# A change to a kernel

A Trainium2 kernel in raw Bass. Each change is traced through the code before it is run; then its result is given, and at the end why.

## The inputs

The reference program's inputs, by name, type and shape:

~~~text
x: float32 [1, 1024, 128]
ctx_768: float32 [1, 6404, 96]
L0_xattn_Wq: float32 [128, 128]
L0_xattn_bq: float32 [128]
L0_xattn_Wk: float32 [96, 128]
L0_xattn_bk: float32 [128]
L0_xattn_Wv: float32 [96, 128]
L0_xattn_bv: float32 [128]
L0_xattn_Wo: float32 [128, 128]
L0_xattn_bo: float32 [128]
L0_ffn_Wp: float32 [128, 128]
L0_ffn_sim_matrix: float32 [8, 128]
L0_ffn_temperature: float32 []
L0_ffn_W1: float32 [8, 128, 512]
L0_ffn_b1: float32 [8, 512]
L0_ffn_W2: float32 [8, 512, 128]
L0_ffn_b2: float32 [8, 128]
L1_xattn_Wq: float32 [128, 1024]
L1_xattn_Wk: float32 [96, 1024]
L1_xattn_Wv: float32 [96, 1024]
L1_xattn_Wo: float32 [1024, 128]
L1_xattn_bo: float32 [128]
L1_ffn_kernel: bfloat16 [128, 128]
L1_ffn_input_scale: float32 [1]
L1_ffn_kernel_scale: float32 [1]
L1_ffn_bias: bfloat16 [128]
L2_xattn_Wq: float32 [128, 128]
L2_xattn_bq: float32 [128]
L2_xattn_Wk: float32 [96, 128]
L2_xattn_bk: float32 [128]
L2_xattn_Wv: float32 [96, 128]
L2_xattn_bv: float32 [128]
L2_xattn_Wo: float32 [128, 128]
L2_xattn_bo: float32 [128]
L2_ffn_gamma: float32 [128]
L2_ffn_beta: float32 [128]
L2_ffn_Wr: float32 [128, 8]
L2_ffn_br: float32 [8]
L2_ffn_W1: float32 [8, 128, 512]
L2_ffn_b1: float32 [8, 512]
L2_ffn_W2: float32 [8, 512, 128]
L2_ffn_b2: float32 [8, 128]
L3_xattn_Wq: float32 [128, 128]
L3_xattn_Wk: float32 [128, 96]
L3_xattn_Wv: float32 [128, 96]
L3_xattn_Wo: float32 [128, 128]
L3_ffn_gate_w: float32 [16, 128]
L3_ffn_expert_bias: float32 [16]
L3_ffn_w_gate: float32 [16, 128, 128]
L3_ffn_w_up: float32 [16, 128, 128]
L3_ffn_w_down: float32 [16, 128, 128]
L3_ffn_shared_gate_w: float32 [128, 128]
L3_ffn_shared_up_w: float32 [128, 128]
L3_ffn_shared_down_w: float32 [128, 128]
~~~

## The kernel

This version passes the check below. Parts that the changes do not touch are left out, as marked.

~~~python
from contextlib import ExitStack
import concourse.bass as bass
from concourse import mybir
F32 = mybir.dt.float32
F32R = mybir.dt.float32r
I32 = mybir.dt.int32
BF16 = mybir.dt.bfloat16
ACT = mybir.ActivationFunctionType
ALU = mybir.AluOpType
AX = mybir.AxisListType
P = 128
D = 128
C = 96
T = 1024
NT = T // P
HT = 512
S = 6404
SF = S // P
# ... lines 19 to 26 left out
E8 = 8
F = 512
NF = F // P
# ... lines 30 to 34 left out
NP = H // 2
# ... lines 36 to 40 left out
CLIP = 1e4 * HD8 ** 0.5
HUGE = 3e38
# ... lines 43 to 45 left out
VW = 64
# ... lines 47 to 90 left out
KWHEN = {5: ((0, 0), (0, 1), (0, 2), (0, 3)), 9: ((1, 0), (1, 1)), 10: ((1, 2), (1, 3))}
NSPLIT = 5
QSTORE = 6
# ... lines 94 to 99 stand in the diff
FROM1 = 41
INVERSE1 = {8 + 4 * k: k for k in range(8)}
SCALED1 = {22: 0, 38: 1}
# ... lines 103 to 106 left out
NCOLS = 19
# ... lines 108 to 111 left out
TRIPLES = {2: 1, 3: 0, 4: 1, 5: 0}
TURNED = {CENTRED: 2, CENTRED + 1: 1}
# ... lines 114 to 130 left out
FINISH_A = dict(moved=1, lengths=2, reciprocal=4, spread=5, weighted=7, output=8, residual=10, mean=11, centred=13, squares=13,
                variance=15, root=16, inverse=18, spread8=19, normal=21, scores=22, gates=23, choice=25, turned=42, shares=44)
FINISH_B = dict(moved=0, lengths=0, reciprocal=1, spread=1, weighted=2, output=2, residual=3, mean=3, centred=4, squares=4,
                variance=5, root=5, inverse=7, spread8=7, normal=8, scores=8, gates=8, choice=9, turned=13, shares=14)
# ... lines 135 to 138 left out
def build_program(nc, a):
    ctx = ExitStack()
    with ctx:
        at = {}
        def sb(name, shape, dt=F32):
            at[name] = (nc.sbuf_base + 31) // 32 * 32
            return ctx.enter_context(nc.sbuf_tensor(name, shape, dt))
# ... lines 146 to 149 left out
        ps = ctx.enter_context(nc.psum_tensor("ps", [P, 8, HT], F32))
        xT = sb("xT", [P, 2, HT])
        work = sb("work", [P, 4, 2, HT])
        z, t1, t2, t3 = (work[:, n] for n in range(4))
# ... lines 154 to 170 left out
        z8 = sb("z8", [P, 2, HT], BF16)
# ... lines 172 to 174 left out
        b1c = sb("b1c", [P, 2, E8 * NF])
        rb1 = sb("rb1", [P, 2, E8 * NF])
        b2c = sb("b2c", [P, 2, E8])
        brow = sb("brow", [P, E8])
        ebrow = sb("ebrow", [P, E16])
        ident = sb("ident", [P, P])
        ones = sb("ones", [P, P])
        ones_b = sb("ones_b", [P, P], BF16)
        mean_d = sb("mean_d", [P, P])
# ... lines 184 to 189 stand in the diff
        peak = sb("peak", [P, 2 * NC + 6])
        bnd = sb("bnd", [P, 8])
# ... lines 192 to 197 left out
        cpeak = sb("cpeak", [P, 2])
# ... lines 199 to 201 left out
        qo = kbf[:, 0:NP * T].rearrange("p (m h n) -> p m h n", m=NP, h=2)
# ... lines 203 to 227 left out
        BQ0, BO0, BQ2, BO2, BO1, GAM, BET, TEMP, SIN, SK, EPS, MODE = range(12)
# ... lines 229 to 231 left out
        wqk1 = vbuf[:, 0:2 * T].rearrange("p (m n) -> p m n", m=2)
# ... lines 233 to 281 left out
        def col(n):
            return cols[:, n:n + 1]
# ... lines 284 to 311 left out
        def since(name, count):
            return begun_at[name] + count
# ... lines 314 to 348 stand in the diff
                pe.matmul(ps[:, 2, 0:2 * P].rearrange("p (a n) -> p a n", a=2), mean_d[:, :],
                          ident[:, :].unsqueeze(1).to_broadcast([P, 2, P]), start=True, stop=True)
            def fill_gap7():
                pe.matmul(ps[:, 7, 0:2 * P].rearrange("p (a n) -> p a n", a=2), mean_d[:, :],
                          ident[:, :].unsqueeze(1).to_broadcast([P, 2, P]), start=True, stop=True)
            def layernorm(k):
                ln_mean(k)
                fill_gap()
                ln_var(k)
                ln_spread(k)
# ... lines 359 to 431 left out
            def key_norms(n, c):
                bank, at = norm_place(n, c)
# ... lines 434 to 486 left out
            def attention8(n, layer):
# ... lines 488 to 493 left out
                def projections1(g, half, jobs):
                    w = [w64[:, 2 * half + m, :] for m in range(2)]
                    bank = ps[:, 7 - half, :]
                    for m, c, p0, p1 in jobs:
# ... lines 498 to 508 left out
                        if m == 0:
# ... lines 510 to 512 left out
                            for at, k0, k1 in runs:
                                for j in range(G):
                                    cut = slice(32 * j, 32 * j + 32)
                                    mm = pe.matmul(bank[cut, at:at + k1 - k0], w[0][:, cut], ctxT[:, c0 + k0:c0 + k1], start=True, stop=True)
                        else:
                            for u in range(p0, p1, P):
                                for j in range(G):
                                    cut = slice(32 * j, 32 * j + 32)
# ... lines 521 to 529 left out
                def covariance(t):
                    pe.wait_ge(s["ccent_ready"], min(3, t // PIECE + 1) if t < SF else 4)
                    k = P if t < SF else TAIL
                    for j in range(C // 32):
                        cut = slice(32 * j, 32 * j + 32)
# ... lines 535 to 537 left out
                def values3(gh, c, p0, p1):
# ... lines 539 to 544 left out
                    for u in range(p0, p1, P):
                        for j in range(G):
                            cut = slice(32 * j, 32 * j + 32)
# ... lines 548 to 551 left out
                def keys_spread(g, c, p0, p1, bank):
                    c0, wd = CHUNKS[c]
                    p1 = min(p1, wd)
                    for j in range(G):
                        cut = slice(32 * j, 32 * j + 32)
# ... lines 557 to 559 left out
                def first_job(k, p0, p1):
# ... lines 561 to 571 left out
                    elif kind == "v":
                        t0, m = VG[c]
                        for u in range(p0 // P, min(p1 // P, m)):
                            for j in range(G):
                                cut = slice(32 * j, 32 * j + 32)
# ... lines 577 to 580 left out
                    else:
                        for j in range(G):
                            cut = slice(32 * j, 32 * j + 32)
# ... lines 584 to 639 left out
                def qk_tail(gh):
                    bank = (4 * SF + 2 * TURNED.get(gh, 0)) % (2 * RING)
# ... lines 642 to 645 left out
                def qk_triple(gh, u):
                    bank = (TRIPLES[gh] + u) % 2 * 3
# ... lines 648 to 714 left out
                def previous_sums(gh):
# ... lines 716 to 718 left out
                    for j in range(G):
                        cut = slice(32 * j, 32 * j + 32)
# ... lines 721 to 926 left out
            def experts8(m):
                def expert(i, u):
# ... lines 929 to 957 left out
                    mm.then_inc(s["eo_ready"], 1)
# ... lines 959 to 970 left out
            pe.wait_ge(s["x_ready"], half_of(0, 1))
# ... lines 972 to 979 left out
            layernorm(1)
            for h in range(2):
                pe.wait_ge(s["z_ready"], half_of(1, h))
# ... lines 983 to 987 left out
            for t in range(NT):
                pe.matmul(ps[:, 6, t * E16:t * E16 + E8], tok(t1, t), wT[:, 5, 0:E8], start=True, stop=True)
# ... lines 990 to 1006 stand in the diff
                pe.wait_ge(s["b1_prod"], p + 1)
                for h in range(2):
# ... lines 1009 to 1017 left out
                mm.then_inc(s["b1_sum"], 1)
            for p in range(NP):
# ... lines 1020 to 1025 stand in the diff
                    pair_squares(p - 1)
                if p >= 2:
                    pair_sums(p - 2)
# ... lines 1029 to 1035 stand in the diff
            def scores1(n, i, b, odd, both=False):
                t, h = i // 2, i % 2
                slot = n % RING1
                halves = range(2) if both else (h,)
                for k, (keys, queries) in enumerate(((k_high, q_high), (k_high, q_low), (k_low, q_high))):
                    for m in halves:
                        at = (t % 4) * P + (HD64 * m if both else 0)
                        for e in range(2):
                            head = slice(HD64 * e, HD64 * (e + 1))
# ... lines 1045 to 1135 left out
            def float8():
                pe.wait_ge(s["f8_ready"], 1)
                for h in range(2):
                    pe.matmul(ps[:, h, :], kernel8q[:, :], z8[:, h, :], start=True, stop=True).then_inc(s["f8_done"], 1)
# ... lines 1140 to 1161 left out
            ln_spread(4)
# ... lines 1163 to 1169 left out
            values8(1, 2, 1)
            spread_bound2()
# ... lines 1172 to 1187 stand in the diff
                mm = pe.matmul(ps[:, 6, t * E16:t * E16 + E8], tok(z, t), wr2[:, :], start=True, stop=True)
            mm.then_inc(s["g_proj"], 1)
            pe.wait_ge(s["gram_copied"], 4)
            experts8(1)
            keep_busy(3, 2)
            layernorm(7)
            pe.wait_ge(s["cov_copied"], 1)
            pe.wait_ge(s["gram_copied"], 4)
            for h in range(2):
                pe.wait_ge(s["z_ready"], half_of(7, h))
                pe.matmul(ps[:, h, :], wT[:, 0, :], z[:, h, :], start=True, stop=True).then_inc(s["q3_proj"], 1)
            keep_busy(1, 7)
            pe.wait_ge(s["q3_ready"], 2)
            for t in range(NT):
# ... lines 1202 to 1208 stand in the diff
            pe.wait_ge(s["q3_ready"], 3)
            pe.matmul(ps[:, 3, 0:1], ones[:, :], stat[:, 8:9], start=True, stop=True).then_inc(s["q3_proj"], 1)
            pe.matmul(ps[:, 5, :], cov[:, :], z[:, 1, :], start=True, stop=True).then_inc(s["q3_proj"], 1)
            pe.wait_ge(s["bound_in"], 3)
            pe.matmul(ps[:, 0, 0:P], bnd[:, 6:7].to_broadcast([P, P]), ident[:, :], start=True, stop=True).then_inc(s["bound_out"], 1)
            keep_busy(1, 7)
            pe.wait_ge(s["q3_ready"], 4)
            pe.matmul(ps[:, 3, 1:2], ones[:, :], stat[:, 1:2], start=True, stop=True).then_inc(s["q3_proj"], 1)
            keep_busy(3, 7)
            def scores3(bank, h, t):
# ... lines 1219 to 1241 left out
            def lengths_spread3(h):
                pe.wait_ge(s["rec_ready"], SUMS[3] + 1 + h)
                for t in range(4 * h, 4 * h + 4):
                    mm = pe.matmul(ps[:, 5, t % 4 * P:(t % 4 + 1) * P], ccol[:, 1, t:t + 1].to_broadcast([P, P]), ident[:, :],
                                   start=True, stop=True)
                mm.then_inc(s["den8"], 1)
            def output3(h):
                pe.wait_ge(s["o_done"], SUMS[3] + 3 + h)
                pe.matmul(ps[:, 3, :], wT[:, 2, :], t1[:, h, :], start=True, stop=True).then_inc(s["wo_ready"], 1)
            def mean8(h):
# ... lines 1252 to 1258 stand in the diff
            def spread8(h):
                pe.wait_ge(s["ln_rec"], half_of(8, h))
                for t in range(4 * h, 4 * h + 4):
                    mm = pe.matmul(ps[:, 5, t % 4 * P:(t % 4 + 1) * P], ccol[:, 1, t:t + 1].to_broadcast([P, P]), ident[:, :],
                                   start=True, stop=True)
                mm.then_inc(s["ln_spread"], 1)
            def gate_scores(h):
                pe.wait_ge(s["z_ready"], half_of(8, h))
# ... lines 1267 to 1349 left out
            def turn_out(h):
                pe.wait_ge(s["x_ready"], half_of(8, h))
# ... lines 1352 to 1372 left out
        def _(act):
            def load_table(k, func):
# ... lines 1375 to 1381 stand in the diff
                    act.wait_ge(s["ln_var"], half_of(k, h))
                    act.activation(ccol[:, 0, 4 * h:4 * h + 4], ps[:, var_bank[h], 0:4 * VW].rearrange("p (t w) -> p t w", w=VW)[:, :, 0],
                                   ACT.Sqrt, bias=col(EPS)).then_inc(s["ln_std"], 1)
            def layernorm(k):
                ln_sq(k)
                ln_std(k)
            def queries8():
                act.wait_ge(s["q_proj"], 1)
                act.activation(t1, ps[:, 0:2, :], ACT.Identity, bias=col(BQ0)).then_inc(s["q_split"], 1)
                act.activation(qs[:, 0, :].rearrange("p (h n) -> p h n", h=2).bitcast(F32R), ps[:, 0:2, :], ACT.Identity,
                               bias=col(BQ0)).then_inc(s["q_split"], 1)
                act.wait_ge(s["q_split"], 1)
                act.activation(t2b, t1, ACT.Square, scale=SHRINK).then_inc(s["norm_qsq"], 1)
            def values8(layer, c):
                t0, m = VG[c]
                act.wait_ge(s["v_proj"], CHUNKED[layer] + c + 1)
                act.activation(vx[:, t0:t0 + m, :, 0:HD8],
                               ps[:, 4 + c % 2, 0:m * P].rearrange("p (t h w) -> p t h w", t=m, h=H),
                               ACT.Copy).then_inc(s["v_copied"], 1)
            def keys8(between):
                for c in range(NC):
# ... lines 1403 to 1409 left out
                    act.activation(ksplit[c % NSPLIT][:, 0:wd].bitcast(F32R), ps[:, 6 + c % 2, 0:wd], ACT.Copy).then_inc(s["k_high"], 1)
# ... lines 1411 to 1429 left out
            def exps8_triples(gh, layer):
                flat = probs[:, :, :].rearrange("p r n -> p (r n)")
                def triple(i, v, last):
                    bank = (TRIPLES[gh] + v) % 2 * 3
# ... lines 1434 to 1439 left out
            def exps8_loop(layer, ready, base, triples=False):
# ... lines 1441 to 1445 left out
                for gh in range(2 * NG):
# ... lines 1447 to 1460 left out
                    act.wait_ge(s["av_done"], SF + (gh * ST + TILES[layer] + 1))
                    act.wait_ge(s[ready], gh * (2 * ST) + 2 * ST + base)
# ... lines 1463 to 1469 stand in the diff
                act.activation(ccol[:, 0, 4 * h:4 * h + 4],
                               ps[:, 3, 4 * h * VW:4 * (h + 1) * VW].rearrange("p (t w) -> p t w", w=VW)[:, :, 0],
                               ACT.Sqrt, bias=col(EPS)).then_inc(s["ln_std"], 1)
# ... lines 1473 to 1476 left out
            def finish3(h, at, func):
# ... lines 1478 to 1487 left out
                if CUT_AT[h][0] == at:
                    act.wait_ge(s["z_ready"], half_of(8, h))
                    act.activation(z_cut[h][0], z[:, h, :], ACT.Copy).then_inc(s["z_parts"], 1)
            def turned_copied(n):
                act.wait_ge(s["wt_turned"], n + 1)
                into = turned16[:, 0:3 * E16, :].rearrange("p (m e) n -> p m e n", m=3)[:, :, n - 1, :] if n else turned16[:, 3 * E16:, :]
                act.activation(into, ps[:, 4, 0:3 * P].rearrange("p (m n) -> p m n", m=3), ACT.Copy).then_inc(s["wt_copied"], 1)
            def hidden8(m, e, f):
                n = e + E8 * m
                act.wait_ge(s["h_ready"], n * NF + f + 1)
                if f == 0 and m:
                    act.wait_ge(s["eo_ready"], n + 2)
                act.activation(hid[:, f, :, :], ps[:, 2 * (f % 2):2 * (f % 2) + 2, :], ACT.Relu if m else ACT.Gelu,
                               bias=b1c[:, m, e * NF + f:e * NF + f + 1]).then_inc(s["hid_ready"], 1)
            def share_copied8(n, h):
# ... lines 1503 to 1505 left out
                act.activation(t3[:, h, :], ps[:, 6, :], ACT.Copy).then_inc(s["cb_copied"], 1)
            def hidden_high(e, f):
                act.wait_ge(s["hid_ready"], e * NF + f + 3)
                act.activation(hid_high[f], hid[:, f, :, :], ACT.Copy).then_inc(s["hid_high"], 1)
# ... lines 1510 to 1551 left out
            for g in range(1, NVG, 2):
                t0, m = VG[g]
                if g == 9:
                    act.wait_ge(s["sim_ready"], 1)
                    act.activation(stat[0:E8, 3:4], stat[0:E8, 2:3], ACT.Sqrt).then_inc(s["sim_root"], 1)
# ... lines 1557 to 1566 left out
            for h in range(2):
                act.wait_ge(s["z_ready"], half_of(1, h))
                act.activation(z_high[0][:, h, :], z[:, h, :], ACT.Copy).then_inc(s["z_parts"], 1)
            act.wait_ge(s["in_cols"], 16 * NCOLS)
# ... lines 1571 to 1579 left out
            act.activation(route[:, 0, 0:NT], ps[:, 6, 0:NT * E16].rearrange("p (t e) -> p t e", t=NT)[:, :, E8],
                           ACT.Sqrt).then_inc(s["route_act"], 1)
            load_table(2, ACT.Exp)
            act.wait_ge(s["route_in"], 1)
            act.activation(route[:, 2, 0:NT * E8], route[:, 1, 0:NT * E8], ACT.Exp).then_inc(s["route_act"], 1)
            load_table(1, ACT.Gelu)
            experts0()
            load_table(5, ACT.Sqrt)
            layernorm(2)
            act.wait_ge(s["gram_ready"], 1)
            for e in range(2):
                rows = slice(HD64 * e, HD64 * (e + 1))
                act.activation(gram[rows, :, rows],
                               ps[rows, 6:8, :].rearrange("p a (m n) -> p (a m) n", n=P)[:, :, rows], ACT.Copy)\
# ... lines 1594 to 1604 stand in the diff
                unit = p * PU + i
                b = u % BANKS1
                if p is not first_pair or u >= BUF1:
# ... lines 1608 to 1645 left out
            act.activation(t2b, ps[:, 0:2, :], ACT.Square, bias=col(BQ2)).then_inc(s["norm_qsq"], 1)
            act.wait_ge(s["q_proj"], 3)
            act.activation(klo[:, 1, HT:2 * HT], ps[:, 3, :], ACT.Identity, bias=bqs[:, 0:1])
            act.activation(klo[:, 0, HT:2 * HT].bitcast(F32R), ps[:, 3, :], ACT.Identity, scale=lane[:, 3:4], bias=bqs[:, 1:2])\
                .then_inc(s["k_high"], 1)
            act.activation(t1, ps[:, 0:2, :], ACT.Identity, bias=col(BQ2)).then_inc(s["k_high"], 1)
            for c in range(VEARLY):
                values8(2, c)
            load_table(3, ACT.Exp)
# ... lines 1655 to 1665 stand in the diff
                act.activation(z_high[1][:, h, :], z[:, h, :], ACT.Copy).then_inc(s["z_parts"], 1)
            act.wait_ge(s["route_in"], 2)
            act.activation(route[:, 2, 0:NT * E8], route[:, 1, 0:NT * E8], ACT.Exp).then_inc(s["route_act"], 1)
            load_table(5, ACT.Relu)
            experts8(1)
            load_table(5, ACT.Sqrt)
            layernorm(7)
            def query_high(h):
                act.activation(q_first[0:C, h, :], z[0:C, h, :], ACT.Copy).then_inc(s["part_high"], 1)
            def query_kept(h):
                act.wait_ge(s["part_high"], NC + h + 1)
                act.activation(q_second[C:P, h, :], q_first[0:32, h, :].bitcast(F32), ACT.Copy).then_inc(s["part_kept"], 1)
                for row in (32, 64):
                    act.activation(q_third[row - 32:row, h, :], q_first[row:row + 32, h, :].bitcast(F32), ACT.Copy).then_inc(s["part_kept"], 1)
            def query_rest(h):
                act.wait_ge(s["part_rest"], 4 * NC + 3 * h + 1)
                act.activation(q_first[C:P, h, :], q_second[0:32, h, :].bitcast(F32), ACT.Copy).then_inc(s["part_kept"], 1)
# ... lines 1683 to 1685 left out
            act.activation(t3b, z, ACT.Square).then_inc(s["b1_copied"], 1)
# ... lines 1687 to 1689 left out
            act.activation(stat[:, 11:12], ps[:, 3, 1:2], ACT.Sqrt, scale=1.0 / T, bias=col(EPS)).then_inc(s["sim_root"], 1)
# ... lines 1691 to 1746 left out
        def _(pool):
# ... lines 1748 to 1892 left out
            def first_parts(m, e, landed):
# ... lines 1894 to 1898 left out
                pool.tensor_tensor(w_low[m][u], whole, w_high[m][u].bitcast(F32), ALU.subtract).then_inc(s["w1_parts"], 1)
            def second_parts0(e):
# ... lines 1901 to 1905 left out
                pool.tensor_tensor(w2_low[u], whole, w2_high[u].bitcast(F32), ALU.subtract).then_inc(s["w2_parts"], 1)
# ... lines 1907 to 1917 left out
            def key_parts1(n):
                wd = width1(0, n % NC)
                whole, high = k_low[n % RING1][:, 0:wd], k_high[n % RING1][:, 0:wd]
                pool.wait_ge(s[f"kv_in{n % NLOAD}"], 32 * (n // NLOAD + 1))
                pool.tensor_copy(high, whole.bitcast(F32)).then_inc(s["k1_parts"], 1)
# ... lines 1923 to 1929 stand in the diff
                    pool.tensor_copy(q_high[p % 2][h], qo[:, p, h, :]).then_inc(s["q_copied"], 1)
                    pool.wait_ge(s["q_copied"], 2 * (p * 2 + h) + 1)
                    pool.tensor_tensor(q_low[p % 2][h], qo[:, p, h, :], q_high[p % 2][h].bitcast(F32), ALU.subtract)\
                        .then_inc(s["q_copied"], 1)
            def parts1(times):
                for n in range(EARLY, times * NP * NC):
                    key_parts1(n)
                    p, c = divmod(n - (times - 1) * NC, times * NC)
# ... lines 1938 to 1943 stand in the diff
            query_parts1(1, range(2))
            with pool.If(mode1 < 1):
# ... lines 1946 to 1951 left out
            def weight_parts16(n):
# ... lines 1953 to 1959 left out
                pool.tensor_tensor(cut16[n][:, 1], maps16[n], cut16[n][:, 0].bitcast(F32), ALU.subtract).then_inc(s["w1_parts"], 1)
# ... lines 1961 to 1963 left out
        def _(dve):
            steps = [0]
            def then(ins):
                steps[0] += 1
# ... lines 1968 to 1991 stand in the diff
                ln_out(k)
            def best(sc, E, K):
                shape = [P, NT, E, E]
                at = 4 * T
                cmp = flat[:, at:at + NT * E * E].rearrange("p (t e f) -> p t e f", t=NT, e=E)
                eq = flat[:, at + NT * E * E:at + 2 * NT * E * E].rearrange("p (t e f) -> p t e f", t=NT, e=E)
                other = sc.unsqueeze(2).to_broadcast(shape)
                own = sc.unsqueeze(3).to_broadcast(shape)
                earlier = before[:, 0:E, 0:E].unsqueeze(1).to_broadcast(shape)
# ... lines 2001 to 2057 left out
            def shift(layer, count, unit, scores, largest, least, mode):
                sub = s[f"shift_sub{layer}"]
                def subtract():
# ... lines 2061 to 2079 left out
                dve.tensor_copy(xT[:, h, :], ps[:, h, :]).then_inc(s["x_ready"], 1)
# ... lines 2081 to 2134 left out
            def key_norms(n, q):
                bank, at = norm_place(n, 4 * q)
# ... lines 2137 to 2170 left out
            def attention8(n, layer, bo):
# ... lines 2172 to 2238 left out
                def shifts8(p):
# ... lines 2240 to 2246 left out
                    def subtract():
                        dve.wait_ge(s["scores_ready"], unit + UNITS[layer] + 2)
                        dve.wait_ge(s[f"max_known{layer}"], p * 2 + 2)
                        for j in range(G):
                            band = slice(32 * j, 32 * j + 32)
                            ins = dve.scalar_tensor_tensor(out=scores[band], in0=scores[band], scalar=-CLIP if layer == 0 else -HUGE,
# ... lines 2253 to 2342 left out
            def weighted_last(m, bias, op0):
                n = E8 * m + E8 - 1
                for h in range(2):
                    ins = dve.scalar_tensor_tensor(out=t1[:, h, :], in0=ps[:, 4 + h, :], scalar=bias, in1=t3[:, h, :],
# ... lines 2347 to 2352 left out
                    dve.tensor_tensor(xT[:, h, :], xT[:, h, :], t1[:, h, :], ALU.add).then_inc(s["x_ready"], 1)
# ... lines 2354 to 2376 left out
            def experts8(m):
                for i in range(E8 // 2):
                    for u in range(2):
# ... lines 2380 to 2397 left out
                        else:
# ... lines 2399 to 2401 left out
                            dve.tensor_tensor(xT[:, :, :], xT[:, :, :], t1, ALU.add).then_inc(s["moe_acc"], 1)
# ... lines 2403 to 2432 left out
            def finish3(h, at):
                when = FINISH_B if h else FINISH_A
                if when["moved"] == at:
                    dve.wait_ge(s["av_done"], TILES[3] + RING + (h + 1) * ST)
                    then(dve.tensor_copy(t1[:, h, :], ps[:, 6 + h, :]))
                if when["reciprocal"] == at:
                    dve.wait_ge(s["den_ready"], H + 2 + h)
                    dve.reciprocal(ccol[:, 1, 4 * h:4 * h + 4], ps[:, 3, 4 * h:4 * h + 4]).then_inc(s["rec_ready"], 1)
                if when["weighted"] == at:
                    dve.wait_ge(s["den8"], 4 * NG + 1 + h)
                    dve.tensor_tensor(t1[:, h, :], t1[:, h, :], ps[:, 5, :], ALU.mult).then_inc(s["o_done"], 1)
                if when["residual"] == at:
# ... lines 2445 to 2457 stand in the diff
                    dve.wait_ge(s["z_ready"], half_of(8, h))
                    dve.wait_ge(s["z_parts"], 9 + 2 * h)
                    dve.tensor_tensor(z_cut[h][1], z[:, h, :], z_cut[h][0].bitcast(F32), ALU.subtract).then_inc(s["z_parts"], 1)
# ... lines 2461 to 2478 left out
            dve.tensor_tensor(t2, t1, t1, ALU.mult).then_inc(s["p_ready"], 1)
# ... lines 2480 to 2488 left out
            then(dve.reduce_max(tokens(1), r8(0), AX.X))
            dve.tensor_tensor(r8(1), r8(0), per_token(1, E8), ALU.subtract).then_inc(s["route_in"], 1)
# ... lines 2491 to 2493 left out
            then(dve.reduce_sum(tokens(2), r8(2), AX.X))
            then(dve.reciprocal(tokens(2), tokens(2)))
# ... lines 2496 to 2504 stand in the diff
                if p < NP:
                    dve.wait_ge(s["b1_r"], p + 1)
# ... lines 2507 to 2509 left out
                if p:
                    dve.wait_ge(s["b1_sum"], p)
                    dve.reduce_max(peak[:, p - 1:p], ps[:, 6:8, :], AX.XY).then_inc(s["b1_max"], 1)
# ... lines 2513 to 2551 left out
            def reciprocal_part1(p, k):
                h, cut = k // 4, slice(k % 4 * P, (k % 4 + 1) * P)
                dve.wait_ge(s["den_copied"], p + DENS[1] + 1)
                ins = dve.reciprocal(t2[:, h, cut], t2[:, h, cut])
# ... lines 2556 to 2639 left out
            for h in range(2):
                dve.wait_ge(s["wo_ready"], WOUT[1] + 1 + h)
                dve.scalar_tensor_tensor(out=xT[:, h, :], in0=ps[:, h, :], scalar=col(BO1), in1=xT[:, h, :],
                                         op0=ALU.add, op1=ALU.add).then_inc(s["x_ready"], 1)
            def operands8():
                dve.wait_ge(s["z_ready"], half_of(3, 1))
                to_float8(z8[:, :, :], z8[:, :, :], stat[:, 5:6], t1, t2).then_inc(s["f8_ready"], 1)
            def output8():
                for h in range(2):
# ... lines 2649 to 2651 left out
                    dve.tensor_tensor(xT[:, h, :], xT[:, h, :], z8[:, h, :], ALU.add).then_inc(s["x_ready"], 1)
# ... lines 2653 to 2672 left out
            dve.wait_ge(s["k_high"], NC + 2)
            dve.scalar_tensor_tensor(out=qh[:, 0, :], in0=klo[:, 1, HT:2 * HT], scalar=lane[:, 2:3], in1=klo[:, 0, HT:2 * HT],
# ... lines 2675 to 2692 stand in the diff
            then(dve.tensor_tensor(r8(6), r8(2), per_token(2, E8), ALU.mult))
            sel = best(r8(6), E8, 2)
            then(dve.tensor_tensor(r8(7), r8(6), sel, ALU.mult))
            then(dve.reduce_sum(stat[:, 23:24], picks[:, 0:E8], AX.X))
# ... lines 2697 to 2700 left out
            layernorm(7)
            def query_rest(h):
                dve.wait_ge(s["part_high"], NC + h + 1)
                dve.tensor_tensor(q_second[0:C, h, :], z[0:C, h, :], q_first[0:C, h, :].bitcast(F32), ALU.subtract).then_inc(s["part_rest"], 1)
# ... lines 2705 to 2712 left out
            dve.reduce_sum(stat[:, 8:9], ps[:, 2, 0:NT], AX.X).then_inc(s["q3_ready"], 1)
# ... lines 2714 to 2716 left out
            dve.reduce_max(bnd[:, 6:7], ps[:, 6, 0:NT], AX.X).then_inc(s["bound_in"], 1)
# ... lines 2718 to 2730 left out
            dve.reciprocal(stat[:, 12:13], stat[:, 11:12]).then_inc(s["sim_ready"], 1)
# ... lines 2732 to 2783 left out
                dve.tensor_tensor(xT[:, h, :], xT[:, h, :], ps[:, 4 + h, :], ALU.add).then_inc(s["x_ready"], 1)
# ... lines 2785 to 2798 left out
        def _(sp):
# ... lines 2800 to 2962 left out
            def experts8(m, l, free):
                sp.wait_ge(s["x_ready"], half_of(free - 1, 1))
                for e in range(E8):
                    u = e % 2
                    slot = experts_at[m][:, u * 2 * F:(u + 1) * 2 * F]
                    if m:
                        sp.wait_ge(s["eo_ready"], e + E8 * m + 1)
# ... lines 2970 to 2972 left out
                    if m == 0:
                        sp.wait_ge(s["eo_ready"], e + 1)
# ... lines 2975 to 2981 left out
                    if m == 0 and e >= 2:
                        for c in range(EARLY):
                            if c * (E8 - 2) // EARLY == e - 2:
# ... lines 2985 to 2994 stand in the diff
                attention1(1)
            with sp.Else():
# ... lines 2997 to 2999 left out
            into = a["out"].rearrange("o (p t) d -> (o p) t d", t=NT)
# ... lines 3001 to 3030 left out
~~~

## The check

Each version is built for the chip and then run in the instruction-level simulator with its race detector on. The run must end, and the outputs must be finite and agree with the reference within bounds. A version can fail by a data race, a semaphore race, a deadlock, NaN or inf, wrong values, a read of memory that it has not written, or a refusal by the build. The simulator fills memory that was never written with NaN and refuses most reads of bytes that still belong to an earlier tile.

## Change 1, to the kernel above

~~~diff
--- before.py
+++ after.py
@@ -94,6 +94,7 @@
 QLOAD = 8
 KFIRST = KPARTS[-1][0] * (HT // P) // RING * RING
 EARLY = 7
+BEFORE_NORM = 4
 RING1 = 7
 BUF1 = 6
 BANKS1 = 3
@@ -184,6 +185,7 @@
         dsel = sb("dsel", [P, P])
         before = sb("before", [P, E16, E16])
         ccol = sb("ccol", [P, 2, NT])
+        twin = sb("twin", [P, 2, NT])
         stat = sb("stat", [P, 32])
         cov = sb("cov", [P, P])
         heads = sb("heads", [P, 32], BF16)
@@ -314,35 +316,36 @@
         var_bank = (3, 1)
         def half_of(n, h):
             return 2 * n + h + 1
+        def measured(k, h):
+            return half_of(k if k < 6 else k - 1, h)
         def mode_of(engine, layer):
             engine.wait_ge(s["mode_set"], layer + 1)
             return engine.value_load(cols[0:1, MODE + layer:MODE + layer + 1].bitcast(I32), min_val=0, max_val=2)
         block = ctx.enter_context(nc.Block())
         @block.tensor
         def _(pe):
-            def ln_mean(k):
-                src = z if k == 6 else xT[:, :, :]
+            def ln_mean(k, between=None):
                 for h in range(2):
-                    if k == 6:
-                        pe.wait_ge(s["z_ready"], half_of(5, h))
-                    else:
-                        pe.wait_ge(s["x_ready"], half_of(k if k < 6 else k - 1, h))
-                    pe.matmul(ps[:, h, :], mean_d[:, :], src[:, h, :], start=True, stop=True).then_inc(s["ln_mean"], 1)
+                    pe.wait_ge(s["x_ready"], measured(k, h))
+                    pe.matmul(ps[:, h, :], mean_d[:, :], xT[:, h, :], start=True, stop=True).then_inc(s["ln_mean"], 1)
+                    if h == 0 and between:
+                        between()
             def keep_busy(count, bank):
                 for _ in range(count):
                     pe.matmul(ps[:, bank, :].rearrange("p (a n) -> p a n", a=4), mean_d[:, :],
                               ident[:, :].unsqueeze(1).to_broadcast([P, 4, P]), start=True, stop=True)
             def ln_var(k):
                 for h in range(2):
-                    pe.wait_ge(s["ln_sq"], 2 * k + h + 1)
+                    pe.wait_ge(s["ln_sq"], measured(k, h))
                     for t in range(4 * h, 4 * h + 4):
                         mm = pe.matmul(ps[:, var_bank[h], t % 4 * VW:(t % 4 + 1) * VW], tok(t2, t), mean_d[:, 0:VW], start=True, stop=True)
                     mm.then_inc(s["ln_var"], 1)
             def ln_spread(k):
+                factors, bank = (twin[:, 1, :], 4) if k == 6 else (ccol[:, 1, :], 0)
                 for h in range(2):
                     pe.wait_ge(s["ln_rec"], half_of(k, h))
                     for t in range(4 * h, 4 * h + 4):
-                        mm = pe.matmul(ps[:, h, (t % 4) * P:(t % 4 + 1) * P], ccol[:, 1, t:t + 1].to_broadcast([P, P]),
+                        mm = pe.matmul(ps[:, bank + h, (t % 4) * P:(t % 4 + 1) * P], factors[:, t:t + 1].to_broadcast([P, P]),
                                        ident[:, :], start=True, stop=True)
                     mm.then_inc(s["ln_spread"], 1)
             def fill_gap():
@@ -990,17 +993,21 @@
                 mm = pe.matmul(ps[:, 6, t * E16 + E8:t * E16 + E8 + 1], tok(t2, t), ones[:, 0:1], start=True, stop=True)
             mm.then_inc(s["g_proj"], 1)
             experts0()
-            keep_busy(3, 2)
-            layernorm(2)
-            pe.wait_ge(s["z_ready"], half_of(2, 1))
+            def key_gram(pairs):
+                for p in pairs:
+                    cut = slice(p * P, (p + 1) * P)
+                    mm = pe.matmul(ps[:, 6 + p // 4, (p % 4) * P:(p % 4 + 1) * P], wqk1[0:C, 0, cut], wqk1[0:C, 0, cut],
+                                   start=True, stop=True)
+                return mm
+            pe.wait_ge(s["in_qk1"], 16)
+            pe.wait_ge(s["cb_copied"], 2 * E8 + 1)
+            key_gram(range(NP - 2))
+            ln_mean(2, lambda: key_gram(range(NP - 2, NP)).then_inc(s["gram_ready"], 1))
             pe.wait_ge(s["piece_used"], 1)
-            pe.matmul(ps[:, 4, 0:P], cpeak[:, 0:1].to_broadcast([P, P]), ident[:, :], start=True, stop=True)
+            pe.matmul(ps[:, 4, 0:P], cpeak[:, 0:1].to_broadcast([P, P]), ident[:, :], start=True, stop=True).then_inc(s["gram_ready"], 1)
+            ln_var(2)
+            ln_spread(2)
             pe.wait_ge(s["in_qk1"], 32)
-            for p in range(NP):
-                cut = slice(p * P, (p + 1) * P)
-                mm = pe.matmul(ps[:, 6 + p // 4, (p % 4) * P:(p % 4 + 1) * P], wqk1[0:C, 0, cut], wqk1[0:C, 0, cut],
-                               start=True, stop=True)
-            mm.then_inc(s["gram_ready"], 1)
             def pair_squares(p):
                 pe.wait_ge(s["gram_copied"], 2)
                 pe.wait_ge(s["b1_copied"], p + 1)
@@ -1020,6 +1027,7 @@
                 if p >= 2:
                     pe.wait_ge(s["b1_copied"], p - 1)
                 for h in range(2):
+                    pe.wait_ge(s["z_ready"], half_of(2, h))
                     mm = pe.matmul(ps[:, 2 * (p % 2) + h, :], wqk1[:, 1, p * P:(p + 1) * P], z[:, h, :], start=True, stop=True)
                 mm.then_inc(s["b1_q"], 1)
                 if p:
@@ -1029,7 +1037,7 @@
             pair_squares(NP - 1)
             pair_sums(NP - 2)
             pair_sums(NP - 1)
-            pe.wait_ge(s["b1_copied"], NP)
+            pe.wait_ge(s["b1_copied"], NP + 1)
             mode1 = mode_of(pe, 1)
             def chunk_in(n):
                 pe.wait_ge(s["k1_parts"], 2 * (n + 1))
@@ -1172,16 +1180,12 @@
             values8(1, 2, 2)
             attention8(1, 2)
             layernorm(5)
-            ln_mean(6)
             pe.transpose(ps[:, 2, 0:P], wT[:, 1, :], ident[:, :]).then_inc(s["gram_ready"], 1)
-            fill_gap7()
-            ln_var(6)
-            fill_gap7()
             ln_spread(6)
             pe.wait_ge(s["in_cols"], 16 * NCOLS)
             pe.wait_ge(s["gram_copied"], 3)
             pe.matmul(ps[:, 2, P:2 * P], wT[:, 5, :], wk3[:, :], start=True, stop=True).then_inc(s["gram_ready"], 1)
-            for _ in range(4):
+            for _ in range(2):
                 fill_gap7()
             for t in range(NT):
                 pe.wait_ge(s["z_ready"], half_of(6, t // 4))
@@ -1202,7 +1206,7 @@
                 mm = pe.matmul(ps[:, 2, t:t + 1], tok(z, t), stat[:, 0:1], start=True, stop=True)
             mm.then_inc(s["q3_proj"], 1)
             pe.matmul(ps[:, 4, :], cov[:, :], z[:, 0, :], start=True, stop=True).then_inc(s["q3_proj"], 1)
-            pe.wait_ge(s["b1_copied"], NP + 1)
+            pe.wait_ge(s["b1_copied"], NP + 2)
             for t in range(NT):
                 mm = pe.matmul(ps[:, 6, t:t + 1], tok(t3b, t), ones_b[:, 0:1], start=True, stop=True)
             mm.then_inc(s["b1_sum"], 1)
@@ -1252,7 +1256,7 @@
                 pe.wait_ge(s["x_ready"], half_of(7, h))
                 pe.matmul(ps[:, 5, :], mean_d[:, :], xT[:, h, :], start=True, stop=True).then_inc(s["ln_mean"], 1)
             def variance8(h):
-                pe.wait_ge(s["ln_sq"], 2 * 8 + h + 1)
+                pe.wait_ge(s["ln_sq"], measured(8, h))
                 for t in range(4 * h, 4 * h + 4):
                     mm = pe.matmul(ps[:, 3, t * VW:(t + 1) * VW], tok(t2, t), mean_d[:, 0:VW], start=True, stop=True)
                 mm.then_inc(s["ln_var"], 1)
@@ -1375,7 +1379,7 @@
                 act.activation(warm[:, k:k + 1], ones[:, 0:1], func)
             def ln_sq(k):
                 for h in range(2):
-                    act.wait_ge(s["ln_cent"], 2 * k + h + 1)
+                    act.wait_ge(s["ln_cent"], measured(k, h))
                     act.activation(t2[:, h, :], t1[:, h, :], ACT.Square).then_inc(s["ln_sq"], 1)
             def ln_std(k):
                 for h in range(2):
@@ -1463,7 +1467,7 @@
                     act.activation(probs[:, r, 0:HT], ps[:, (4 * r + (2 * TURNED.get(gh, 0) if triples else 0)) % (2 * RING), :], ACT.Exp, scale=HD8 ** -0.5)\
                         .then_inc(s["exp_done"], 2)
             def squares8(h):
-                act.wait_ge(s["ln_cent"], 2 * 8 + h + 1)
+                act.wait_ge(s["ln_cent"], measured(8, h))
                 act.activation(t2[:, h, :], t1[:, h, :], ACT.Square).then_inc(s["ln_sq"], 1)
             def root8(h):
                 act.wait_ge(s["ln_var"], half_of(8, h))
@@ -1594,11 +1598,13 @@
                     .then_inc(s["gram_copied"], 1)
             for p in range(NP):
                 act.wait_ge(s["b1_q"], p + 1)
-                act.activation(qo[:, p, :, :], ps[:, 2 * (p % 2):2 * (p % 2) + 2, :], ACT.Copy)
+                if p < NP - 1:
+                    act.activation(qo[:, p, :, :], ps[:, 2 * (p % 2):2 * (p % 2) + 2, :], ACT.Copy)
                 if p >= 2:
                     act.wait_ge(s["b1_prod"], p)
                 act.activation((t2b, t3b)[p % 2], ps[:, 2 * (p % 2):2 * (p % 2) + 2, :], ACT.Copy)\
                     .then_inc(s["b1_copied"], 1)
+            act.activation(qo[:, NP - 1, :, :], ps[:, 2:4, :], ACT.Copy).then_inc(s["b1_copied"], 1)
             load_table(2, ACT.Exp)
             mode1 = mode_of(act, 1)
             def exp1(p, odd, i, u, ready, base):
@@ -1655,11 +1661,12 @@
             exps8(2)
             load_table(5, ACT.Sqrt)
             layernorm(5)
-            ln_sq(6)
-            act.wait_ge(s["gram_ready"], 2)
+            for h in range(2):
+                act.wait_ge(s["ln_var"], half_of(6, h))
+                act.activation(twin[:, 1, 4 * h:4 * h + 4], twin[:, 0, 4 * h:4 * h + 4], ACT.Sqrt, bias=col(EPS)).then_inc(s["ln_std"], 1)
+            act.wait_ge(s["gram_ready"], 3)
             act.activation(wT[:, 5, :], ps[:, 2, 0:P], ACT.Copy).then_inc(s["gram_copied"], 1)
-            ln_std(6)
-            act.wait_ge(s["gram_ready"], 3)
+            act.wait_ge(s["gram_ready"], 4)
             act.activation(wT[:, 0, :], ps[:, 2, P:2 * P], ACT.Copy).then_inc(s["gram_copied"], 1)
             for h in range(2):
                 act.wait_ge(s["z_ready"], half_of(6, h))
@@ -1923,7 +1930,7 @@
                 pool.wait_ge(s["k1_parts"], 2 * n + 1)
                 pool.tensor_tensor(whole, whole.bitcast(F32), high.bitcast(F32), ALU.subtract).then_inc(s["k1_parts"], 1)
             def query_parts1(p, halves):
-                pool.wait_ge(s["b1_copied"], p + 1)
+                pool.wait_ge(s["b1_copied"], p + 1 if p < NP - 1 else p + 2)
                 for h in halves:
                     if p >= 2:
                         pool.wait_ge(s["scores_ready"], UNITS[1] + (p - 1) * PU - 1 + h)
@@ -1938,6 +1945,8 @@
                     if c in (RING1, RING1 + 3) and 1 <= p < NP - 1:
                         query_parts1(p + 1, ((c - RING1) // 3,))
             for n in range(EARLY):
+                if n == BEFORE_NORM:
+                    pool.wait_ge(s["z_ready"], half_of(2, 1))
                 key_parts1(n)
             query_parts1(0, range(2))
             mode1 = mode_of(pool, 1)
@@ -1968,24 +1977,57 @@
                 ins.then_inc(s["dve_step"], 1)
                 dve.wait_ge(s["dve_step"], steps[0])
             def ln_center(k):
-                src = z if k == 6 else xT[:, :, :]
                 for h in range(2):
-                    dve.wait_ge(s["ln_mean"], 2 * k + h + 1)
-                    dve.tensor_tensor(t1[:, h, :], src[:, h, :], ps[:, h, :], ALU.subtract).then_inc(s["ln_cent"], 1)
+                    dve.wait_ge(s["ln_mean"], measured(k, h))
+                    dve.tensor_tensor(t1[:, h, :], xT[:, h, :], ps[:, h, :], ALU.subtract).then_inc(s["ln_cent"], 1)
             def ln_rec(k):
                 for h in range(2):
                     dve.wait_ge(s["ln_std"], half_of(k, h))
                     dve.reciprocal(ccol[:, 1, 4 * h:4 * h + 4], ccol[:, 0, 4 * h:4 * h + 4]).then_inc(s["ln_rec"], 1)
             def ln_out(k):
-                dve.wait_ge(s["ln_cent"], 2 * k + 2)
+                dve.wait_ge(s["ln_cent"], measured(k, 1))
                 for h in range(2):
-                    dve.wait_ge(s["ln_spread"], 2 * k + h + 1)
-                    ins = dve.tensor_tensor((z8 if k == 3 else z)[:, h, :], t1[:, h, :], ps[:, h, :], ALU.mult)
-                    if k == 6:
-                        then(ins)
-                        dve.wait_ge(s["in_cols"], 16 * NCOLS)
-                        ins = dve.tensor_scalar(z[:, h, :], z[:, h, :], col(GAM), col(BET), ALU.mult, ALU.add)
-                    ins.then_inc(s["z_ready"], 1)
+                    dve.wait_ge(s["ln_spread"], half_of(k, h))
+                    dve.tensor_tensor((z8 if k == 3 else z)[:, h, :], t1[:, h, :], ps[:, h, :], ALU.mult).then_inc(s["z_ready"], 1)
+            def twin_norms():
+                def lanes(n, h):
+                    return twin[:, n, 4 * h:4 * h + 4]
+                def variance(h):
+                    dve.wait_ge(s["ln_std"], half_of(5, h))
+                    then(dve.tensor_copy(lanes(0, h), ps[:, var_bank[h], 0:4 * VW].rearrange("p (t w) -> p t w", w=VW)[:, :, 0]))
+                def reciprocal(h):
+                    dve.wait_ge(s["ln_std"], half_of(5, h))
+                    dve.reciprocal(ccol[:, 1, 4 * h:4 * h + 4], ccol[:, 0, 4 * h:4 * h + 4]).then_inc(s["ln_rec"], 1)
+                def variance_after(h):
+                    dve.wait_ge(s["ln_rec"], half_of(5, h))
+                    then(dve.tensor_tensor(lanes(0, h), lanes(0, h), ccol[:, 1, 4 * h:4 * h + 4], ALU.mult))
+                    dve.tensor_tensor(lanes(0, h), lanes(0, h), ccol[:, 1, 4 * h:4 * h + 4], ALU.mult).then_inc(s["ln_var"], 1)
+                def factors(h):
+                    dve.wait_ge(s["ln_std"], half_of(6, h))
+                    then(dve.reciprocal(lanes(1, h), lanes(1, h)))
+                    dve.tensor_tensor(lanes(1, h), lanes(1, h), ccol[:, 1, 4 * h:4 * h + 4], ALU.mult).then_inc(s["ln_rec"], 1)
+                def first_out(h):
+                    dve.wait_ge(s["ln_spread"], half_of(5, h))
+                    dve.tensor_tensor(t2[:, h, :], t1[:, h, :], ps[:, h, :], ALU.mult).then_inc(s["z_ready"], 1)
+                ln_center(5)
+                then(dve.tensor_scalar(rb1[:, 0, :], b1c[:, 1, :], 0.0, None, ALU.max))
+                then(dve.reduce_sum(stat[:, 24:25], b2c[:, 1, :], AX.X))
+                reciprocal(0)
+                variance(0)
+                variance(1)
+                reciprocal(1)
+                variance_after(0)
+                variance_after(1)
+                factors(0)
+                dve.wait_ge(s["ln_cent"], measured(5, 1))
+                first_out(0)
+                factors(1)
+                first_out(1)
+                dve.wait_ge(s["in_cols"], 16 * NCOLS)
+                for h in range(2):
+                    dve.wait_ge(s["ln_spread"], half_of(6, h))
+                    then(dve.tensor_tensor(z[:, h, :], t1[:, h, :], ps[:, 4 + h, :], ALU.mult))
+                    dve.tensor_scalar(z[:, h, :], z[:, h, :], col(GAM), col(BET), ALU.mult, ALU.add).then_inc(s["z_ready"], 1)
             def layernorm(k):
                 ln_center(k)
                 ln_rec(k)
@@ -2445,13 +2487,13 @@
                     dve.wait_ge(s["wo_ready"], WOUT[3] + 1 + h)
                     dve.tensor_tensor(xT[:, h, :], xT[:, h, :], ps[:, 3, :], ALU.add).then_inc(s["x_ready"], 1)
                 if when["centred"] == at:
-                    dve.wait_ge(s["ln_mean"], 2 * 8 + h + 1)
+                    dve.wait_ge(s["ln_mean"], measured(8, h))
                     dve.tensor_tensor(t1[:, h, :], xT[:, h, :], ps[:, 5, :], ALU.subtract).then_inc(s["ln_cent"], 1)
                 if when["inverse"] == at:
                     dve.wait_ge(s["ln_std"], half_of(8, h))
                     dve.reciprocal(ccol[:, 1, 4 * h:4 * h + 4], ccol[:, 0, 4 * h:4 * h + 4]).then_inc(s["ln_rec"], 1)
                 if when["normal"] == at:
-                    dve.wait_ge(s["ln_cent"], 2 * 8 + h + 1)
+                    dve.wait_ge(s["ln_cent"], measured(8, h))
                     dve.wait_ge(s["ln_spread"], 2 * 8 + h + 1)
                     dve.tensor_tensor(z[:, h, :], t1[:, h, :], ps[:, 5, :], ALU.mult).then_inc(s["z_ready"], 1)
                 if CUT_AT[h][1] == at:
@@ -2496,9 +2538,8 @@
             dve.tensor_tensor(r8(7), r8(2), per_token(2, E8), ALU.mult).then_inc(s["comb_ready"], 1)
             experts0()
             layernorm(2)
-            dve.wait_ge(s["in_qk1"], 32)
             dve.memset(gram[0:HD64, :, HD64:P], 0.0)
-            dve.wait_ge(s["gram_ready"], 1)
+            dve.wait_ge(s["gram_ready"], 2)
             dve.reduce_max(cpeak[:, 1:2], ps[:, 4, 0:P], AX.X)
             dve.memset(gram[HD64:P, :, 0:HD64], 0.0).then_inc(s["b1_prod"], 1)
             for p in range(NP + 1):
@@ -2675,18 +2716,15 @@
                                      op0=ALU.mult, op1=ALU.add).then_inc(s["q_split"], 1)
             set_mode2()
             attention8(1, 2, BO2)
-            layernorm(5)
-            dve.wait_ge(s["z_ready"], half_of(5, 1))
-            then(dve.tensor_tensor(xT[:, :, :], xT[:, :, :], z, ALU.add))
-            then(dve.tensor_scalar(rb1[:, 0, :], b1c[:, 1, :], 0.0, None, ALU.max))
-            then(dve.reduce_sum(stat[:, 24:25], b2c[:, 1, :], AX.X))
-            layernorm(6)
+            twin_norms()
             tokens_low(1)
             dve.wait_ge(s["g_proj"], 2)
             logits = ps[:, 6, 0:NT * E16].rearrange("p (t e) -> p t e", t=NT)[:, :, 0:E8]
             then(dve.tensor_tensor(r8(0), logits, brow[:, :].unsqueeze(1).to_broadcast([P, NT, E8]), ALU.add))
             then(dve.reduce_max(tokens(1), r8(0), AX.X))
             dve.tensor_tensor(r8(1), r8(0), per_token(1, E8), ALU.subtract).then_inc(s["route_in"], 1)
+            dve.wait_ge(s["z_ready"], half_of(5, 1))
+            then(dve.tensor_tensor(xT[:, :, :], xT[:, :, :], t2, ALU.add))
             dve.wait_ge(s["route_act"], 3)
             then(dve.reduce_sum(tokens(2), r8(2), AX.X))
             then(dve.reciprocal(tokens(2), tokens(2)))
@@ -2985,10 +3023,12 @@
                                 keys_values1(c, 0, c)
             attention0()
             experts8(0, "L0_ffn_", 2)
-            sp.wait_ge(s["x_ready"], half_of(2, 1))
             for m, (name, n) in enumerate((("Wk", C), ("Wq", D))):
+                sp.wait_ge(s["eo_ready"], E8 + 1 + m)
+                if m:
+                    sp.wait_ge(s["in_qk1"], 16)
                 sp.dma_start(wqk1[0:n, m, :], a["L1_xattn_" + name]).then_inc(s["in_qk1"], 16)
-            sp.wait_ge(s["b1_copied"], NP)
+            sp.wait_ge(s["b1_copied"], NP + 1)
             sp.dma_start(wo8, a["L1_xattn_Wo"].rearrange("(m p) n -> p m n", p=P)).then_inc(s["in_qk1"], 16)
             mode1 = mode_of(sp, 1)
             with sp.If(mode1 < 1):
~~~

### Trace

1. Hunks, in order.
- `BEFORE_NORM = 4`; new SBUF `twin` [P,2,NT].
- `measured`: counts of `x_ready`, `ln_mean`, `ln_cent`, `ln_sq` skip norm 6.
- PE `ln_spread(6)`: reads `twin[:,1]`, writes banks 4, 5.
- PE layer 1: `key_gram` (banks 6, 7, `wqk1`) moves around `ln_mean(2)`; `gram_ready` gains one increment; waits on `in_qk1` 16, `cb_copied` 17.
- PE projections wait on `z_ready` per half; later `b1_copied` waits rise by one.
- PE drops `ln_mean(6)`, `ln_var(6)`, four fillers.
- ACT: last `qo` copy moves, with its own `b1_copied` increment; Sqrt of `twin[:,0]` into `twin[:,1]`; `gram_ready` 3, 4.
- Pool: `b1_copied` p+2 for the last pair; wait on `z_ready` 6.
- DVE: `twin_norms` (`twin`, `ccol`, `t1`, `t2`, `z`, banks 0, 1, 3, 4, 5); `in_qk1` wait removed; `xT += t2` moves later.
- SP: `wqk1` loads wait on `eo_ready` 9, 10 and `in_qk1` 16; `wo8` on `b1_copied` NP+1.

2. Counts. Norms 0–5 give 12 increments of `ln_mean`, `ln_cent`, `ln_sq`; norm 7 gives 13, 14 = `measured(7,h)`, norm 8 gives 15, 16 = `measured(8,h)`. `ln_var`: PE gives 12, `variance_after` 13, 14 = `half_of(6,h)`. `ln_std` 13, 14 come from the new Sqrt, `ln_rec` 13, 14 from `factors`, `ln_spread` 13, 14 from `ln_spread(6)`. `z_ready`: `first_out` 11, 12, the final loop 13, 14. All waits are reachable.

3. Can DVE's `ln_var` increments pass for PE's? `variance_after(0)` follows `variance(1)`, which waits on `ln_std` 12, itself after `ln_var` 12. PE's increments are complete by then. PE's `ln_var(7)` needs `ln_sq` 13, behind `x_ready` 13, which DVE produces after `twin_norms`. Producers never interleave.

4. Banks in `twin_norms`. `variance(h)` reads bank 3, then bank 1, after `ln_std` 11, 12, so ACT's read of that bank is over. Does `ln_spread(5)` overwrite bank 1 before `variance(1)` reads it? It waits on `ln_rec` 12, given by `reciprocal(1)`, which follows `variance(1)` and its `then` wait. Bank 0 is written after `ln_rec` 11; its reader `ln_center(5)` h=0 finished before `ln_sq` 11. Banks 4, 5 are written after `ln_rec` 13, 14, long after `x_ready` 11, 12, and read after `ln_spread` 13, 14.

5. `twin` and `ccol`. `twin[:,0]` is written by `variance` before any read; each read-after-write has `then` or `ln_rec` 11+h. ACT reads it after `ln_var` 13+h; `factors` touches `twin[:,1]` after `ln_std` 13+h; PE reads after `ln_rec` 13+h. All float32, one PSUM input at most. The arithmetic: the first output has variance v·r², r = 1/sqrt(v+eps), and mean zero up to rounding, so the factor r/sqrt(v·r²+eps) on `t1` reproduces the second norm.

6. `t2` now holds norm 5's output until `xT += t2`. `first_out(h)` waits on `ln_spread` 11+h, which completes after PE's `ln_var(5)` reads of `t2` (matmuls complete in program order, per the Trainium skill, "TensorE: Matmul & The Clock Gate"). Does anything overwrite `t2` before the add? Between them DVE runs `tokens_low(1)` and writes through `r8`/`tokens`; those definitions are left out, as is `flat`. `best` runs after the add. The add waits on `z_ready` 12; ACT's next printed `t2` write, `ln_sq(7)`, comes after `x_ready` 13.

7. Moved `rb1` and `stat[:,24:25]` writes: they sit after `ln_center(5)` rather than after `z_ready` 12. Their inputs `b1c`, `b2c` were read before `in_cols` 16·NCOLS in the old order too, so that wait never guarded them; the earlier guard is left out.

8. `gram_ready`. New order: 1 on the last gram matmul, 2 on the bank 4 matmul, 3 transpose, 4 product. ACT's gram copy waits on 1, DVE's `reduce_max` on 2, ACT's later copies on 3, 4. The transpose into bank 2 and its copy are ordered by `gram_ready` 3, the product by `gram_copied` 3.

9. Banks 6, 7 for the early gram. `share_copied8` reads bank 6 and increments `cb_copied`; `key_gram` waits on 2·E8+1 = 17, whereas E8 experts × 2 halves give 16. The callers and `experts0` are left out. The same offset shows in `hid_ready` (e·NF+f+3) and in SP's `eo_ready` 9, 10 against the existing ACT wait n+2 (10 at n=8), which suggests layer 0 yields 10 `eo_ready` increments; 9 and 10 are then reachable. For 17 the printed lines decide nothing. Bank 7's last reader is also left out.

10. Bank 4 matmul. It used to follow `z_ready` 6; it now follows `ln_mean(2)`, which waits on `x_ready` 6 = `measured(2,1)`. `weighted_last` reads banks 4+h into `t1` before the `xT` add that increments `x_ready`, so the reads are over. The gram for pairs NP−2, NP−1 follows only `x_ready` 5 but touches banks 6, 7.

11. SP loads into `wqk1`, a view of `vbuf`. The wait on `x_ready` 6 is replaced by `eo_ready` 9 for Wk and 10 for Wq; `eo_ready` is incremented by the expert's output matmul. Whether expert weights or `hid` parts share those bytes of `vbuf`, and who reads last, is left out. On `in_qk1`: the second DMA waits for 16, so 16 means Wk alone, 32 both; `wo8` is issued after `b1_copied` NP+1, behind PE's wait on 32. The hazard of two transfers on one semaphore, in the Trainium skill's "DMA: Bandwidth & Descriptors", is avoided.

12. Removed `dve.wait_ge(s["in_qk1"], 32)`. It stood before the `gram` memsets. The first memset now follows `ln_out(2)`'s waits: `ln_spread` 6 comes after PE's wait on `in_qk1` 16, not 32. It conflicts only if `gram` overlaps Wq's bytes or storage freed by `x_ready` 6; the latter is covered through `ln_mean(2)`. ACT's gram copy now waits on `gram_ready` 1 after `ln_std(2)`, so also behind `x_ready` 6. The definition of `gram` is left out.

13. `qo` and `b1_copied`. For p = 0…NP−2 the `qo` copy precedes the incrementing copy as before. For p = NP−1 (odd for even NP, so banks 2:4) the `t3b` copy gives NP, the `qo` copy NP+1. PE, SP and Pool (p+2 = NP+1) all wait for NP+1; the later increment on `t3b` = z² becomes NP+2, matched on PE. `pair_squares(NP-1)` starts at NP while ACT still reads banks 2, 3: does it write them? Its banks are left out; DVE's printed reduce for sums uses 6:8, and in middle trips 0–3 are occupied by alternating projections, so it points to 4, 5.

14. Projections p=0 write banks 0, 1 after `z_ready` 5, 6, each given by the `ln_out(2)` read of that bank. Pool's wait on `z_ready` 6 before `key_parts1(4)` only delays; PE needs `k1_parts` after that point, so no cycle forms.

15. Space: `twin` adds 64 bytes per partition.

16. Weighing. Every printed counter balances and every printed new access has its ordering line. Open points rest on omitted lines: `cb_copied` 17 (deadlock if only 16 exist), the earlier `wqk1` loads and gram banks (race), `t2` surviving `tokens_low(1)` (wrong values). The riskiest printed access is the read of bank 1 in `variance(1)`, closed by placing `reciprocal(1)`, hence `ln_rec` 12, after its `then`. The forecast is a pass, with a data race the likeliest alternative.

Verdict before the run: it passes the check (chance of passing: 66 in 100).

### Result

The version passed the check.

## Why change 1 passed

A near version failed with a data race:

~~~text
PsumBankConflict: PSUM bank conflict (core 0): Activation READ(ps) and the earlier DVE READ(ps) both use PSUM bank 3, partitions 0-31, and nothing orders them: the earlier instruction is DVE instruction #1648 and engine Activation is only synchronized with DVE instructions through #1645.
Prior Instruction I-64960 : DVE TensorCopy wait:S[ln_var]>=11 out=[dt.float32@twin_set:[[16, 128], [1, 4]]] in=[dt.float32@ps_set+1536:[[4096, 128], [64, 4]]]  update:S[dve_step]++1
[cut]
~~~

From that version to this one:

~~~diff
--- before.py
+++ after.py
@@ -1994,5 +1994,5 @@
                     return twin[:, n, 4 * h:4 * h + 4]
                 def variance(h):
-                    dve.wait_ge(s["ln_var"], half_of(5, h))
+                    dve.wait_ge(s["ln_std"], half_of(5, h))
                     then(dve.tensor_copy(lanes(0, h), ps[:, var_bank[h], 0:4 * VW].rearrange("p (t w) -> p t w", w=VW)[:, :, 0]))
                 def reciprocal(h):
@@ -2013,6 +2013,6 @@
                 then(dve.tensor_scalar(rb1[:, 0, :], b1c[:, 1, :], 0.0, None, ALU.max))
                 then(dve.reduce_sum(stat[:, 24:25], b2c[:, 1, :], AX.X))
+                reciprocal(0)
                 variance(0)
-                reciprocal(0)
                 variance(1)
                 reciprocal(1)
~~~

The tight spot is the new DVE copy in `variance(h)`: it reads `ps[:, var_bank[h], ...]`, bank 3 and then bank 1, the banks that ACT's Sqrt in `ln_std` also reads. The Trainium skill, "PSUM — Partial Sum Buffer", states that two engines on one bank and quadrant at once collide, read against read included, and that colliding readers mostly get wrong data.

The near version had `dve.wait_ge(s["ln_var"], half_of(5, h))`. ACT's `ln_std(5)` waits on that same count, so `ln_var` 11 released both readers together. The message names the DVE side: I-64960, a `TensorCopy` into `twin` with `wait:S[ln_var]>=11`, on bank 3, partitions 0-31. The message names the other side only as an Activation READ of the same bank, and that instruction's own line is cut; it is likely the Sqrt of `ln_std(5)` for h=0, the printed ACT read of bank 3 that `ln_var` 11 releases. Message and skill agree.

This version waits on `s["ln_std"]`, 11 and 12, which the Sqrt increments itself, so ACT has left the bank. Either hunk closes bank 3, since `reciprocal(0)`, now first, also waits on `ln_std` 11. For bank 1 the changed wait is the guard: `variance(1)` precedes `reciprocal(1)`, so no earlier DVE instruction of `twin_norms` waits on `ln_std` 12 (that conflict not run). DVE's other readers of these banks in `finish3` are not part of this pair. The simulator pass settles nothing about the chip.

The trace in hindsight. The forecast was right. Step 4 decided it: it saw that `variance(h)` reads banks 3 and 1 "after `ln_std` 11, 12". Two side remarks are wrong, and neither touches the verdict. Step 10 says that the gram for pairs NP−2, NP−1 touches banks 6 and 7; `wqk1` holds T = 8·P columns per matrix, so NP is 8 and both pairs fall in bank 7 by `6 + p // 4`. Step 9 speaks of the same offset, but 17 against 16 is one extra, while e·NF+f+3 is two above the plain e·NF+f+1.

Step 16 named the read of bank 1, the sibling of the bank 3 read that collided, and credited the place of `reciprocal(1)`, which guards against PE's overwrite; against ACT's read of bank 1 the guard is, by the code, the `ln_std` wait.

Steps 6, 7, 9, 11 and 12 rested on left-out lines; step 9's 10 `eo_ready` increments and step 13's banks 4, 5 were guesses. The result settles, for the simulator, that `cb_copied` reaches 17 and `eo_ready` 10, that the earlier `wqk1` loads and gram banks raise no race, and that `t2` survives until the add.

To carry over. When a change adds a second engine's read of one PSUM bank and quadrant, check that it is ordered after the first reader's completion (here by the wait on `ln_std`), not only after the producer's count that releases both. Two reads of one bank and quadrant conflict too.
